# A change to a kernel

A Trainium2 kernel in Tile. Each change is traced through the code before it is run; then its result is given, and at the end why.

## The inputs

From the reference program:

~~~python
kernel_name = 'mk_perceiver_d2_seqx_r2_9e5c8c'
~~~

The reference program's inputs, by name, type and shape:

~~~text
x: float32 [8, 64, 512]
ctx_1024: float32 [8, 1601, 512]
mask_BxS2_bf1: bool [8, 1601]
L0_xattn_Wq: float32 [1024, 512]
L0_xattn_Wkv: float32 [2048, 512]
L0_xattn_Wout: float32 [512, 1024]
L0_xattn_b_out: float32 [512]
L0_attn_q_w: float32 [1024, 512]
L0_attn_k_w: float32 [256, 512]
L0_attn_v_w: float32 [256, 512]
L0_attn_o_w: float32 [512, 1024]
L0_attn_dw_r: float32 [512, 1, 7]
L0_attn_pw_r: float32 [512, 512]
L0_attn_dw_i: float32 [512, 1, 7]
L0_attn_pw_i: float32 [512, 512]
L0_attn_gate_w: float32 [512, 512]
L0_attn_alpha_raw: float32 [1]
L0_ffn_W_proj: float32 [512, 512]
L0_ffn_b_proj: float32 [512]
L0_ffn_W_gate: float32 [512, 8]
L0_ffn_W1: float32 [8, 512, 2048]
L0_ffn_b1: float32 [8, 2048]
L0_ffn_ln1_g: float32 [8, 2048]
L0_ffn_ln1_b: float32 [8, 2048]
L0_ffn_W2: float32 [8, 2048, 512]
L0_ffn_b2: float32 [8, 512]
L0_ffn_ln_g: float32 [512]
L0_ffn_ln_b: float32 [512]
L1_xattn_Wq: float32 [512, 512]
L1_xattn_bq: float32 [512]
L1_xattn_Wk: float32 [512, 512]
L1_xattn_bk: float32 [512]
L1_xattn_Wv: float32 [512, 512]
L1_xattn_bv: float32 [512]
L1_xattn_Wp: float32 [512, 512]
L1_xattn_bp: float32 [512]
L1_xattn_q_gamma: float32 [32]
L1_xattn_q_beta: float32 [32]
L1_xattn_k_gamma: float32 [32]
L1_xattn_k_beta: float32 [32]
L1_attn_Wq: float32 [512, 512]
L1_attn_Wk: float32 [512, 512]
L1_attn_Wv: float32 [512, 512]
L1_attn_u: float32 [16, 32]
L1_attn_v: float32 [16, 32]
L1_attn_Wo: float32 [512, 512]
L1_attn_bo: float32 [512]
L1_ffn_w1: float32 [2048, 512]
L1_ffn_b1: float32 [2048]
L1_ffn_w2: float32 [512, 2048]
L1_ffn_b2: float32 [512]
~~~

## The kernel

This version passes the check below. Parts that the changes do not touch are left out, as marked.

~~~python
import functools
from contextlib import ExitStack
import numpy as np
import concourse.bass as bass
import concourse.tile as tile
from concourse import mybir
from concourse.bass import ds, ts
from concourse.masks import make_identity
F32 = mybir.dt.float32
BF16 = mybir.dt.bfloat16
U8 = mybir.dt.uint8
U32 = mybir.dt.uint32
# ... lines 13 to 15 left out
PSUM = bass.MemoryType.PSUM
DRAM = bass.MemoryType.DRAM
P = 128
B, S, D = 8, 64, 512
NT = B * S // P
DC = D // P
# ... lines 22 to 28 left out
class Ctx:
    def __init__(self, tc, pool):
# ... lines 31 to 33 left out
        self.ident = pool.tile([P, P], F32, tag="ident", name="ident")
# ... lines 35 to 37 left out
    def copy(self, out, in_):
        self.turn += 1
        if self.turn % 2:
            self.nc.vector.tensor_copy(out, in_)
        else:
            self.nc.scalar.copy(out, in_)
# ... lines 44 to 60 left out
    def normalizer(self, pool, x, known=None):
        _, mv, rstd = known or self.statistics(pool, x)
# ... lines 63 to 89 left out
NK = len(KT)
# ... lines 91 to 93 left out
NPAIR = LAST // 2
# ... lines 95 to 102 left out
def l0_xattn(K, x, d, ternary):
    tc, nc = K.tc, K.nc
    with ExitStack() as es:
        wp = es.enter_context(tc.tile_pool(name="a_w", bufs=1))
        cp = es.enter_context(tc.tile_pool(name="a_ctx", bufs=NPAIR))
# ... lines 108 to 121 left out
        zp = es.enter_context(tc.tile_pool(name="a_z", bufs=1))
# ... lines 123 to 171 left out
        def piece(shape, name):
            return zp.tile([P, 1024], F32, tag="piece", name=name, bufs=2).rearrange(
                "p (a b) -> p a b", b=shape[-1]
            )
        REST = (NT - 1) * P
        def columns_of(norm, n):
            xnT = zp.tile([P, DC, REST], F32, tag="xnT", name="xnT")
            for t in range(n):
                xn = zp.tile([P, D], F32, tag="xn", name="xn")
                norm(t, xn)
                ps = ps_m.tile([P, DC, P], F32, tag="mm", name="xt_ps")
                for c in range(DC):
                    nc.tensor.transpose(ps[:, c, :], xn[:, ts(c, P)], K.ident)
                K.copy(xnT[:, :, ts(t, P)], ps)
            return xnT
        def keys_side(pair, c, wk, qT):
            for h in range(2):
                nc.tensor.matmul(
                    pair[h], lhsT=wk[ds(h * H2, H2), ts(c, P)], rhs=qT[ds(h * H2, H2), :], start=True, stop=True
                )
        def keys_side_of_rest(xnT):
            for g in range(NG):
# ... lines 194 to 197 left out
                ps = ps_m.tile([P, HALF], F32, tag="mm", name="q_ps")[:, :REST]
# ... lines 199 to 203 left out
                for c in range(DC):
                    pair = [ps_m.tile([P, HALF], F32, tag="mm", name="qk_ps")[:, :REST] for _ in range(2)]
                    keys_side(pair, c, w[:, 1, :], qT)
                    stage = zp.tile([P, B - 2, 2, S], F32, tag="stage", name="stage", bufs=2)
                    for h in range(2):
                        K.copy(stage[:, :, h, :], pair[h].rearrange("p (b q) -> p b q", q=S))
# ... lines 210 to 215 left out
        def some(n):
            for _ in range(n):
# ... lines 218 to 233 left out
        m8 = wp.tile([B * NK, P], U8, tag="m8", name="m8")
        m32 = wp.tile([B * NK, P], F32, tag="m32", name="m32")
# ... lines 236 to 238 left out
        place = [tp.tile([P, 4, 3, QH], F32, tag="pt", name="stage").rearrange("p a b q -> p (a b q)") for _ in range(2)]
        qk = wp.tile([P, DC, HALF], F32, tag="qk", name="qk")
        qT = piece([NG, P], "qT")
        def keys_side_of_first(j):
            n = j + 1
            for i in range(NG // 2):
                g = j * (NG // 2) + i
                pair = [(ps_m.tile([P, DC, 2, S], F32, tag="mm", name="qk_ps") if j else bank([P, DC, 2, S], "qk_ps")) for _ in range(2)]
                for c in range(DC):
                    keys_side([ps[:, c].rearrange("p b q -> p (b q)") for ps in pair], c, wk[:, g, :], qT[:, g, :])
                k, at = divmod((0, 4)[j] + n * i, 6)
                stage = place[k][:, ds(at * DC * P, n * DC * P)].rearrange("p (b c h q) -> p b c h q", b=n, c=DC, h=2)
                for h in range(2):
                    if j:
                        K.copy(stage[:, :, :, h, :], pair[h].rearrange("p c b q -> p b c q"))
                    else:
                        K.copy(qk[:, :, ds(g * P + h * S, S)], pair[h][:, :, 0, :])
                        K.copy(stage[:, 0, :, h, :], pair[h][:, :, 1, :])
# ... lines 257 to 261 left out
        for j in range(2):
# ... lines 263 to 273 left out
            if j == 0:
                for _ in keys_side_of_first(0):
# ... lines 276 to 279 left out
        ps = ps_m.tile([P, B * NK], F32, tag="mm", name="m_ps")
        nc.tensor.transpose(ps, m32, K.ident[: B * NK, : B * NK])
        nc.vector.tensor_scalar(
            bias.rearrange("p b k -> p (b k)"), ps, 1.0, -MASKED, ALU.subtract, ALU.mult
# ... lines 284 to 289 left out
                ternary.scales(ps_m.tile([P, 16], F32, tag="mm", name="w_ps"), ones[:, 0:1])
# ... lines 291 to 293 left out
        class Run:
            def __init__(self):
                self.before = None
            def add(self, mul, take):
# ... lines 298 to 322 left out
            def fourth(self):
                if self.before:
                    mul, take, x_, _ = self.before
# ... lines 326 to 331 left out
        class Scores:
# ... lines 333 to 335 left out
            def keep(self, out, ps):
                nc.scalar.copy(out, ps)
            p1 = u2 = p5 = keep
            def sum(self, j, n, ps, other):
                nc.vector.scalar_tensor_tensor(
                    self.s[:, self.k + j, ts(n, QH)], ps, self.bias[j], other, ALU.add, ALU.add
# ... lines 342 to 352 left out
        def scores(b, qkt, ctxT):
# ... lines 354 to 356 left out
            right = {
# ... lines 358 to 360 left out
            ps = ps_m.tile([P, HALF], F32, tag="mm", name="s_ps")
# ... lines 362 to 365 left out
            for i in range(NPAIR):
                def mul(ps, n, start, i=i):
                    for e in range(2):
                        nc.tensor.matmul(
                            ps,
                            lhsT=ctxT[i][:, Quarters.LEFT[n], ts(e, P)],
                            rhs=right[n][:, e, :],
# ... lines 373 to 376 left out
                run.add(mul, Scores(s, m, b, i))
# ... lines 378 to 380 left out
        def top_of(m):
            ps = ps_m.tile([P, 4, P], F32, tag="mm", name="m_ps")
            for i in range(4):
                nc.tensor.transpose(ps[:, i, :], m[:, ts(i, P)], K.ident)
            top = tp.tile([P, 4], F32, tag="top", name="top")
            nc.vector.tensor_reduce(top, ps, AX.X, ALU.max)
            ps = ps_m.tile([P, HALF], F32, tag="mm", name="top_ps")
            for i in range(4):
                nc.tensor.matmul(
                    ps[:, ts(i, P)], lhsT=top[:, i : i + 1].to_broadcast([P, P]), rhs=K.ident, start=True, stop=True
                )
            return ps
        def softmax(s, top):
            parts = []
            for k in (LAST, *range(0, LAST, 2)):
                n = min(2, NK - k)
                nc.vector.tensor_sub(s[:, k : k + n], s[:, k : k + n], top.unsqueeze(1).to_broadcast([P, n, HALF]))
# ... lines 398 to 413 left out
        class Mixed:
# ... lines 415 to 418 left out
            def keep(self, out, ps, h, n):
                if self.first:
                    nc.scalar.copy(out, ps)
# ... lines 422 to 427 left out
            def p5(self, out, ps):
                if self.first:
                    w = ps_m.tile([P, HALF], F32, tag="mm", name="w_ps")[:, :QH]
                    self.tail(w, 1, 1, True)
                    nc.scalar.copy(out, w)
# ... lines 433 to 445 left out
            def c21(self, ps):
                if self.first:
                    self.tail(ps, 1, 0, False)
                    nc.scalar.copy(self.of(1, 0), ps)
                else:
                    nc.vector.tensor_add(self.of(1, 0), ps, self.of(1, 0))
        def attend(half, s, soft, ctx, o):
# ... lines 453 to 457 left out
            for part, right in enumerate(parts):
                pairs = range(3 * part, 3 * part + 3)
                for m in range(2):
                    def mul(ps, n, start, m=m, pairs=pairs, right=right):
                        for i, pair in enumerate(pairs):
                            nc.tensor.matmul(
                                ps,
                                lhsT=ctx[pair][:, Quarters.LEFT[n], ts(m, P)],
                                rhs=right[n][:, i, :],
# ... lines 467 to 479 left out
                    run.add(mul, Mixed(a, m, part == 0, tail))
                    some(2 * part)
# ... lines 482 to 484 left out
            sums = ps_m.tile([P, NG // 2, S], F32, tag="mm", name="sum_ps")
            for h in range(2):
                nc.tensor.matmul(sums[ds(h * H2, H2)], lhsT=ones, rhs=total4[:, :, h, :], start=True, stop=True)
            rs = tp.tile([P, NG // 2, S], F32, tag="rs", name="rs", bufs=1)
            nc.vector.reciprocal(rs, sums)
            ps = ps_m.tile([P, NG // 2, S], F32, tag="mm", name="v_ps")
            for g in range(NG // 2):
                for c in range(DC):
                    for h in range(2):
                        nc.tensor.matmul(
                            ps[ds(h * H2, H2), g, :],
                            lhsT=wvT[:, c, ds(g * P + h * H2, H2)],
# ... lines 497 to 501 left out
        def project_out(t, o):
            ps = ps_m.tile([P, D], F32, tag="mm", name="o_ps")
            for k in range(0, NG, 3):
                n = min(3, NG - k)
                w = cp.tile([P, 7, QH], F32, tag="pair", name="wo")[:, :6, :]
# ... lines 507 to 511 left out
                nc.sync.dma_start(w, d["L0x_Wo"][ds(k * P, n * P), :].rearrange("(g p) n -> p g n", p=P))
# ... lines 513 to 515 left out
                        ps, lhsT=o[:, g].rearrange("p b q -> p (b q)"), rhs=w[:, i, :], start=g == 0, stop=g == NG - 1
                    )
            nc.vector.tensor_add(x[:, t, :], x[:, t, :], bo)
            nc.vector.tensor_add(x[:, t, :], x[:, t, :], ps)
        o = tp.tile([P, NG, 2, S], F32, tag="o", name="o", bufs=1)
        before = None
        for step in range(2 * B + 1):
            if step < 2 * B:
                b, half = divmod(step, 2)
                if step:
                    now, ctxT = queries_of(b, half), load_columns(b)
                    if half == 0:
                        nc.sync.dma_start(
                            ctxT_tail[:, :, :TAIL], d["ctxT"][b, :, LAST * P :].rearrange("(c p) n -> p c n", p=P)
                        )
                s, m = scores(b, now, ctxT)
                top = top_of(m)
                if step == 1:
                    between = keys_side_of_rest(columns_of(norm_rest, NT - 1))
            if before:
                b0, half0 = divmod(step - 1, 2)
                attend(half0, *before, load_rows(b0), o[:, :, b0 % 2, :])
                if half0 and b0 + 1 < B:
                    nc.sync.dma_start(ctx_tail[:TAIL], d["ctx"][b0 + 1, LAST * P :, :])
            if step < 2 * B:
                before = s, softmax(s, top)
            aside(step)
            if step == 3:
                some(5 * NG)
            if step and step % 4 == 0:
                project_out(step // 4 - 1, o)
                if step < 2 * B:
                    o = tp.tile([P, NG, 2, S], F32, tag="o", name="o", bufs=1)
NLOW = 4
NHIGH = 29
KS = 7
PADL = NHIGH + KS - 1
def fourier_constants():
    n = np.arange(S)
    f = np.arange(S // 2 + 1)
    ang = 2 * np.pi * ((f[:, None] * n[None, :]) % S) / S
    fwd = np.stack([np.cos(ang), -np.sin(ang)])
    w = np.where((f == 0) | (f == S // 2), 1.0, 2.0)[:, None] / S
# ... lines 559 to 577 stand in the diff
        for part in range(2):
            low[b, :, b, part] = fwd[part, :NLOW].T
            ilow[b, part, :, b] = inv[part, :NLOW]
    group = np.arange(64) // NLOW
# ... lines 582 to 624 stand in the diff
        xl = bp.tile([64, D], F32, tag="xl", name="xl")
        ps = pm.tile([P, D], F32, tag="mm", name="xl_ps")
# ... lines 627 to 640 stand in the diff
        for g in range(NG):
            for c in range(DC):
                nc.tensor.matmul(
                    ps[:, g, :], lhsT=qw[:, c, ts(g, P)], rhs=xlT[:, c, :], start=c == 0, stop=c == DC - 1
                )
# ... lines 646 to 651 stand in the diff
            for c in range(DC):
                nc.tensor.matmul(
# ... lines 654 to 684 stand in the diff
        pT = bp.tile([P, 4, P], F32, tag="pT", name="pT")
        ps = pm.tile([P, 4, P], F32, tag="mm", name="pT_ps")
# ... lines 687 to 696 stand in the diff
                ps[:64],
                lhsT=pT[:, n // 2, ds(64 * (n % 2), 64)],
                rhs=ow[:, n // 2, n % 2, :],
# ... lines 700 to 708 stand in the diff
                src = xc[:, c, part].rearrange("p t b l -> p (t b) l")
                for j in range(KS):
                    w = dw[:, c, part, j : j + 1]
                    if j == 0:
                        nc.vector.tensor_scalar_mul(y, src[:, :, ds(j, NHIGH)], w)
# ... lines 714 to 756 stand in the diff
    m = pool.tile([P, NG], F32, tag="sm_m", name="sm_m")
    rs = pool.tile([P, NG], F32, tag="sm_rs", name="sm_rs")
    nc.vector.tensor_reduce(m, s, AX.X, ALU.max)
    nc.vector.tensor_sub(s, s, m.unsqueeze(2).to_broadcast(shape))
    nc.scalar.activation(s, s, AF.Exp)
    nc.vector.tensor_reduce(m, s, AX.X, ALU.add)
    nc.vector.reciprocal(rs, m)
    return rs
def pairs_attend(K, pool, psum, s, rs, vs, e, shared):
    nc = K.nc
    pT = pool.tile([64, NG, P], F32, tag="pa_pT", name="pa_pT")
    for g in range(0, NG, 4):
        ps = psum.tile([P, 4, P], F32, tag="mm", name="pa_t")
        for i in range(4):
            nc.tensor.transpose(ps[:64, i, :], s[:, g + i, :], K.ident)
        K.copy(pT[:, ds(g, 4), :], ps[:64])
    o = pool.tile([P, NG, e], F32, tag="pa_o", name="pa_o")
    ps = psum.tile([P, NG, 64], F32, tag="mm", name="pa_ps")
    for g in range(NG):
        nc.tensor.matmul(ps[:, g, :], lhsT=pT[:, g, :], rhs=vs[g], start=True, stop=True)
    own_heads(K, o, ps, rs, e, shared)
    return o
def own_heads(K, o, ps, rs, e, shared=False):
    if shared:
        K.nc.vector.tensor_mul(o, ps, rs.unsqueeze(2).to_broadcast([P, NG, e]))
        return
    for h in range(2):
        r = ds(64 * h, 64)
        K.nc.vector.tensor_mul(
            o[r], ps[r, :, ds(e * h, e)], rs[r].unsqueeze(2).to_broadcast([64, NG, e])
        )
E_ = 8
HID = 2048
CAP = 128
def routing_constants():
    i = np.arange(P)
    return {
        "c_before": (i[:, None] < i[None, :]).astype(np.float32),
        "c_slot": np.broadcast_to(i.astype(np.float32), (P, P)),
        "c_zero": np.zeros((P, D), np.float32),
        "c_order": np.broadcast_to((E_ - np.arange(E_)).astype(np.float32), (P, NT, E_)),
    }
# ... lines 799 to 801 left out
        self.K, self.pool, self.d = K, pool, d
        self.more = None
# ... lines 804 to 827 left out
def l0_ffn(K, x, d, experts, slots, done, ahead):
    tc, nc = K.tc, K.nc
    with ExitStack() as es:
        wp = es.enter_context(tc.tile_pool(name="c_w", bufs=1))
        bp = es.enter_context(tc.tile_pool(name="c_b", bufs=1))
        lp = es.enter_context(tc.tile_pool(name="c_l", bufs=2))
        experts.more = es.enter_context(tc.tile_pool(name="c_m", bufs=experts.MORE))
        ph = es.enter_context(tc.tile_pool(name="c_psh", bufs=4, space=PSUM))
        pt = es.enter_context(tc.tile_pool(name="c_pst", bufs=2, space=PSUM))
        pm = es.enter_context(tc.tile_pool(name="c_psm", bufs=2, space=PSUM))
        def weight(name, shape, src):
            t = wp.tile(shape, F32, tag=name, name=name)
            nc.scalar.dma_start(t, src)
            return t
        wg = experts.wg
        bpj = weight("L0f_bp", [P, D], bcast_rows(d["L0f_bp"]))
        before = weight("c_before", [P, P], d["c_before"])
        slot = weight("c_slot", [P, P], d["c_slot"])
        order = weight("c_order", [P, NT, E_], d["c_order"])
        g1 = weight("L0f_g1", [P, E_, 16], d["L0f_g1"])
        be1 = weight("L0f_be1", [P, E_, 16], d["L0f_be1"])
        lg = weight("L0f_lg", [P, D], bcast_rows(d["L0f_lg"]))
        lb = weight("L0f_lb", [P, D], bcast_rows(d["L0f_lb"]))
        ones = wp.tile([P, P], F32, tag="ones", name="ones")
        nc.gpsimd.memset(ones, 1.0)
        xf = bp.tile([P, NT, D], F32, tag="xf", name="xf")
        key = bp.tile([P, NT], F32, tag="key", name="key")
        index = bp.tile([P, NT], U32, tag="index", name="index")
        with tc.tile_pool(name="c_q", bufs=1) as qp:
            wpj = experts.wpj
            xn = qp.tile([P, NT, D], F32, tag="xn", name="xn")
            xT = qp.tile([P, DC, B * S], F32, tag="xT", name="xT")
            K.layernorm(lp, x, xn)
            K.tokens_to_columns(pt, "t", xn, xT)
            for t in range(NT):
                ps = pm.tile([P, D], F32, tag="mm", name="xf_ps")
# ... lines 864 to 866 left out
            xfT = qp.tile([P, DC, B * S], F32, tag="xT", name="xfT")
            K.tokens_to_columns(pt, "t", xf, xfT)
            logit = qp.tile([P, NT, E_], F32, tag="logit", name="logit")
            ps = pm.tile([P, NT, E_], F32, tag="mm", name="logit_ps")
# ... lines 871 to 877 left out
            wide = top.unsqueeze(2).to_broadcast([P, NT, E_])
            one = qp.tile([P, NT, E_], F32, tag="one", name="one")
            nc.vector.tensor_reduce(top, logit, AX.X, ALU.max)
            nc.vector.tensor_tensor(one, logit, wide, ALU.is_equal)
            nc.vector.tensor_mul(one, one, order)
            nc.vector.tensor_reduce(top, one, AX.X, ALU.max)
            nc.vector.tensor_tensor(one, one, wide, ALU.is_equal)
            ps = pm.tile([P, NT * E_], F32, tag="mm", name="rank_ps")
            earlier = qp.tile([P, NT, E_], F32, tag="earlier", name="earlier")
# ... lines 887 to 894 left out
            nc.vector.tensor_reduce(place_in, rank, AX.X, ALU.add)
            nc.vector.tensor_scalar(top, top, -float(CAP), float(CAP * E_), ALU.mult, ALU.add)
            nc.vector.tensor_add(key, top, place_in)
            nc.vector.tensor_scalar(place_in, place_in, float(CAP), float(2 * CAP * E_), ALU.is_ge, ALU.mult)
# ... lines 899 to 905 left out
        rp = es.enter_context(tc.tile_pool(name="c_r", bufs=2))
        for t in range(NT):
            nc.gpsimd.tensor_add(x[:, t, :], x[:, t, :], lb)
        def gather(e):
            b1 = rp.tile([P, HID], F32, tag="b1", name="b1")
            b2 = rp.tile([P, D], F32, tag="b2", name="b2")
            nc.scalar.dma_start(b1, bcast_rows(d["L0f_b1"][e]))
            nc.scalar.dma_start(b2, bcast_rows(d["L0f_b2"][e]))
            tok = rp.tile([P, DC, CAP], F32, tag="tok", name="tok")
            ps = pm.tile([P, DC, CAP], F32, tag="mm", name="tok_ps")
            rows = rp.tile([P, NT, P], F32, tag="rows", name="rows")
            if e > 1:
                nc.scalar.dma_start(rows, slots[ts(e, CAP), :].rearrange("p (c n) -> p c n", n=P))
                for c in range(DC):
                    nc.tensor.transpose(ps[:, c, :], rows[:, c, :], K.ident)
            else:
                for t in range(NT):
                    nc.vector.tensor_scalar(
                        rows[:, t, :], slot, float(CAP * e), key[:, t : t + 1], ALU.add, ALU.is_equal
# ... lines 925 to 932 left out
        class Hidden:
            def __init__(self, e, got):
                self.e, (self.tok, self.b1, self.b2) = e, got
                self.w1, self.w2 = experts.held.pop(e)
                self.h = rp.tile([P, HID], F32, tag="h", name="h")
                self.st = rp.tile([P, 4, 6], F32, tag="st", name="st")
                self.hT = rp.tile([P, 16, CAP], F32, tag="hT", name="hT")
            def block(self, n):
                h = self.h[:, ts(n, 512)]
                ps = ph.tile([P, 512], F32, tag="h", name="h_ps")
# ... lines 943 to 948 left out
            def norm(self):
                mv = rp.tile([P, 2], F32, tag="mv", name="mv")
                var = rp.tile([P, 1], F32, tag="var", name="var")
                rstd = rp.tile([P, 1], F32, tag="rstd", name="rstd")
                nc.vector.bn_aggr(mv, self.st.rearrange("p n s -> p (n s)"))
                K.rsqrt(rstd, mv[:, 1:2], 1.0, EPS, var)
                nc.vector.tensor_scalar(self.h, self.h, mv[:, 0:1], rstd, ALU.subtract, ALU.mult)
            def turn(self, n):
                ps = pt.tile([P, 4, CAP], F32, tag="t", name="hT_ps")
                for i in range(4):
                    f = 4 * n + i
                    nc.tensor.transpose(ps[:, i, :], self.h[:, ts(f, P)], K.ident)
                    nc.scalar.activation(
                        self.hT[:, f, :], ps[:, i, :], AF.Gelu,
                        bias=be1[:, self.e, f : f + 1], scale=g1[:, self.e, f : f + 1],
                    )
            def out(self):
                ps = pm.tile([P, D], F32, tag="mm", name="oe_ps")
# ... lines 967 to 970 left out
                oe = rp.tile([P, D], F32, tag="oe", name="oe")
# ... lines 972 to 974 left out
        now, after = Hidden(0, gather(0)), gather(1)
# ... lines 976 to 997 left out
        o = bp.tile([P, NT, D], F32, tag="xf", name="o")
# ... lines 999 to 1005 left out
        for t in range(NT):
            _, mv, rstd = K.statistics(lp, o[:, t : t + 1, :], functools.partial(K.root, lp))
            nc.vector.scalar_tensor_tensor(o[:, t, :], o[:, t, :], mv[:, 0, 0:1], lg, ALU.subtract, ALU.mult)
            nc.vector.scalar_tensor_tensor(x[:, t, :], o[:, t, :], rstd[:, 0:1], x[:, t, :], ALU.mult, ALU.add)
DH = 32
def center_weights(K, pool, w, name):
    nc = K.nc
    for c in range(w.shape[1]):
        m = pool.tile([P, 16], F32, tag=name, name=name)
        w3 = w[:, c, :].rearrange("p (h e) -> p h e", e=DH)
        nc.vector.tensor_reduce(m, w3, AX.X, ALU.add)
        nc.vector.tensor_scalar_mul(m, m, 1.0 / DH)
        nc.vector.tensor_sub(w3, w3, m.unsqueeze(2).to_broadcast([P, 16, DH]))
class Ahead:
    def __init__(self, K, d, keys, queries):
        self.K, self.d, self.pool, self.queries = K, d, keys, queries
    def load(self):
        nc, d = self.K.nc, self.d
        def weight(pool, name, shape, src):
            t = pool.tile(shape, F32, tag=name, name=name)
            nc.sync.dma_start(t, src)
            return t
        def chunks(src):
            return src.rearrange("(c p) n -> p c n", p=P)
        self.wk = weight(self.pool, "L1x_WkT", [P, DC, D], chunks(d["L1x_WkT"]))
        self.bk = weight(self.pool, "L1x_bk", [P, DC], d["L1x_bk"])
        self.across = weight(self.pool, "c_center", [P, P], d["c_center"])
        self.wq = weight(self.queries, "L1x_WqT", [P, DC, D], chunks(d["L1x_WqT"]))
        self.bq = weight(self.queries, "L1x_bq", [P, D], bcast_rows(d["L1x_bq"]))
        self.ctxT = [
            weight(self.queries, f"ctxT{i}", [P, DC, n], chunks(d["ctxT"][0, :, k0 : k0 + n])) for i, (k0, n) in enumerate(CK[:2])
        ]
    def center(self):
        for w in self.wk, self.wq, self.bq.unsqueeze(1):
            center_weights(self.K, self.pool, w, "mean")
def scale_heads(K, pool, y):
# ... lines 1042 to 1047 left out
    nc.vector.tensor_reduce(v, sq.rearrange("p (h e) -> p h e", e=DH), AX.X, ALU.add)
    K.root(pool, r, v, 1.0 / DH, EPS, v)
    nc.vector.tensor_mul(y3, y3, r.unsqueeze(2).to_broadcast([P, 16, DH]))
CK = [(0, 384), (384, 384), (768, 384), (1152, NKV - 1152)]
def l1_xattn(K, x, d, ahead, queries_done, in_last):
    tc, nc = K.tc, K.nc
    NK = len(KT)
    with ExitStack() as es:
        ep = es.enter_context(tc.tile_pool(name="d_e", bufs=1))
        cp = es.enter_context(tc.tile_pool(name="d_c", bufs=5))
        qp = es.enter_context(tc.tile_pool(name="d_sq", bufs=4))
        vp = es.enter_context(tc.tile_pool(name="d_v", bufs=1))
        wp = es.enter_context(tc.tile_pool(name="d_w", bufs=1))
        rp = es.enter_context(tc.tile_pool(name="d_r", bufs=3))
        ps_s = es.enter_context(tc.tile_pool(name="d_ps_s", bufs=3, space=PSUM))
        ps_t = es.enter_context(tc.tile_pool(name="d_ps_t", bufs=2, space=PSUM))
        ps_m = es.enter_context(tc.tile_pool(name="d_ps_m", bufs=2, space=PSUM))
        ps_a = es.enter_context(tc.tile_pool(name="d_ps_a", bufs=1, space=PSUM))
        def weight(pool, name, shape, src):
            t = pool.tile(shape, F32, tag=name, name=name)
            nc.sync.dma_start(t, src)
            return t
        def chunked(pool, name):
            return weight(pool, name, [P, DC, D], d[name].rearrange("(c p) n -> p c n", p=P))
        def place():
            return cp.tile([P, DC, CK[-1][1]], F32, tag="ctxT", name="ctxT")
# ... lines 1074 to 1079 left out
        ctxT = [place() for _ in range(4)]
# ... lines 1081 to 1083 left out
        sel = weight(wp, "c_heads", [P, 64], d["c_heads"])
        past = weight(wp, "c_past", [P, 1], d["c_past"])
        wv = chunked(vp, "L1x_WvT")
        ln = weight(wp, "L1x_ln", [P, 4], d["L1x_ln"])
        bv = weight(wp, "L1x_bv", [P, DC], d["L1x_bv"])
        qb = wp.tile([P, DC, B, 2, S], F32, tag="qb", name="qb")
        wo = chunked(wp, "L1x_Wp")
        bo = weight(wp, "L1x_bp", [P, D], bcast_rows(d["L1x_bp"]))
# ... lines 1092 to 1102 left out
        ps = ps_t.tile([P, DC], F32, tag="t", name="bk_ps")
        nc.tensor.matmul(ps, lhsT=ahead.across, rhs=bk, start=True, stop=True)
        nc.vector.tensor_copy(bk, ps)
        def project_keys(ctxT, c, r):
            sums = None
            for i, (k0, n) in enumerate(CK):
                ps = ps_m.tile([P, D], F32, tag="mm", name="k_ps")
# ... lines 1110 to 1114 left out
                nc.scalar.activation(kT[c][:, ds(k0, n)], ps[:, :n], AF.Identity, bias=bk[:, c : c + 1], scale=1.0)
# ... lines 1116 to 1123 left out
        def deviations():
            for sq, g, r in pending:
                n = CK[2 * g + 1][1]
                ps = ps_t.tile([P, D], F32, tag="t", name="sum_ps")
                for j in range(2):
                    m = CK[2 * g + j][1]
                    nc.tensor.matmul(ps[ds(64 * j, 64), :m], lhsT=sel, rhs=sq[j][:, :m], start=True, stop=True)
                rows = last_sums if g else rp.tile([P, 384], F32, tag="sums", name="sums", bufs=2)
                nc.scalar.copy(rows[:, :384], ps[:, :384])
                if n > 384:
                    nc.scalar.copy(rows[64:, 384:n], ps[64:, 384:n])
                tiles = 4 if g else 3
                ps = ps_t.tile([P, 4, 68], F32, tag="t", name="sumT_ps")
                for t in range(tiles):
                    nc.tensor.transpose(ps[:, t, :], rows[:68, ts(t, P)], K.ident[:68, :68])
                for j in range(2):
                    at, n = 3 * (2 * g + j), tiles if j else 3
                    nc.vector.tensor_scalar(
                        r[:, at : at + n, :], ps[:, :n, ds(64 * j, 4)], 1.0 / DH, EPS, ALU.mult, ALU.add
                    )
                at, n = 6 * g, tiles + 3
# ... lines 1145 to 1148 left out
        def new_r():
            return rp.tile([P, NK, 4], F32, tag="r", name="r", bufs=8)
# ... lines 1151 to 1154 left out
        ps = ps_m.tile([P, D], F32, tag="mm", name="bo_ps")
# ... lines 1156 to 1160 left out
        with tc.tile_pool(name="d_q", bufs=1) as tq, tc.tile_pool(name="d_l", bufs=2) as lp:
            wq, bq = ahead.wq, ahead.bq
            xn = tq.tile([P, NT, D], F32, tag="xn", name="xn")
# ... lines 1164 to 1169 left out
                ps = ps_m.tile([P, D], F32, tag="mm", name="q_ps")
# ... lines 1171 to 1192 left out
        def project_values(ctxT, k):
            i = min(k // 3, 3)
            k0, kn = KT[k]
            at = k0 - CK[i][0]
            ps = ps_m.tile([P, D], F32, tag="mm", name="v_ps")
# ... lines 1198 to 1267 left out
            ps = ps_m.tile([P, D], F32, tag="mm", name="out_ps")
# ... lines 1269 to 1328 left out
def positions():
    pos = np.arange(S - 1, -1, -1, dtype=np.float32)
    inv = (1.0 / 10000.0 ** (np.arange(0, DH, 2, dtype=np.float32) / np.float32(DH))).astype(np.float32)
    ang = (pos[:, None] * inv[None, :]).astype(np.float64)
    r = np.concatenate([np.sin(ang), np.cos(ang)], axis=-1).astype(np.float32)
    of = np.arange(P) // DH % 2
# ... lines 1335 to 1338 left out
class TernaryWeights:
    PIECES = 16
    def __init__(self, K, pool, memory, d):
# ... lines 1342 to 1344 left out
        self.part = pool.tile([P, 2, 8], F32, tag="wpart", name="wpart")
# ... lines 1346 to 1400 left out
def l1_tail(K, x, d, w, known):
    tc, nc = K.tc, K.nc
    FIRST = NT - 1
    with ExitStack() as es:
        ep = es.enter_context(tc.tile_pool(name="e_e", bufs=1, reuse_waits="tile"))
        wp = es.enter_context(tc.tile_pool(name="e_w", bufs=1, reuse_waits="tile"))
        rp = es.enter_context(tc.tile_pool(name="e_r", bufs=2))
        dp = es.enter_context(tc.tile_pool(name="e_d", bufs=1, space=DRAM))
        pe = es.enter_context(tc.tile_pool(name="e_pse", bufs=3, space=PSUM))
        pm = es.enter_context(tc.tile_pool(name="e_psm", bufs=3, space=PSUM))
# ... lines 1411 to 1420 left out
        def weight(pool, name, shape, src):
            t = pool.tile(shape, F32, tag=name, name=name)
            nc.sync.dma_start(t, src)
            return t
        def chunked(t, name):
            t = t.rearrange("p (c n) -> p c n", n=D)
            nc.sync.dma_start(t, d[name].rearrange("(c p) n -> p c n", p=P))
            return t
# ... lines 1429 to 1436 left out
        class Group:
# ... lines 1438 to 1441 left out
            def turn(self):
                for i, t in enumerate(self.tiles):
                    xn = ep.tile([P, D], F32, tag="xn", name="xn")
# ... lines 1445 to 1534 left out
                ps = psum.tile([P, D], F32, tag=tag, name="v_ps")
# ... lines 1536 to 1541 left out
        def probabilities(t):
# ... lines 1543 to 1549 left out
            wide = m.unsqueeze(2).to_broadcast([P, 16, S])
# ... lines 1551 to 1560 left out
                ps = pm.tile([P, D], F32, tag="mm", name="pT_ps")
# ... lines 1562 to 1565 left out
        def attend(t, pT):
            o = [
                pm.tile([P, D], F32, tag="mm", name="o_ps").rearrange("p (c h q) -> p c h q", c=DC, h=2)
# ... lines 1569 to 1589 left out
            ps = pm.tile([P, D], F32, tag="mm", name="out_ps")
# ... lines 1591 to 1650 left out
            ps = pm.tile([P, D], F32, tag="mm", name="o2_ps")
# ... lines 1652 to 1682 left out
def program(tc, d):
    nc = tc.nc
    with tc.tile_pool(name="const", bufs=1) as cp, tc.tile_pool(name="memory", bufs=1, space=DRAM) as memory:
        K = Ctx(tc, cp)
# ... lines 1687 to 1691 left out
        with tc.tile_pool(name="experts", bufs=4) as ep:
# ... lines 1693 to 1701 left out
            ahead = Ahead(
                K, d,
                keys.enter_context(tc.tile_pool(name="keys", bufs=1, side="right")),
                queries.enter_context(tc.tile_pool(name="queries", bufs=1, side="right")),
# ... lines 1706 to 1708 left out
        with tc.tile_pool(name="early", bufs=NT - 1) as sp:
# ... lines 1710 to 1717 left out
def layout(i):
    wkv = i["L0_xattn_Wkv"]
    kw = i["L0_attn_k_w"].reshape(4, 1, 64, D)
    dw = np.stack([i["L0_attn_dw_r"][:, 0], i["L0_attn_dw_i"][:, 0]], 1)
# ... lines 1722 to 1796 left out
~~~

## The check

Each version is built for the chip and then run in the instruction-level simulator with its race detector on. The run must end, and the outputs must be finite and agree with the reference within bounds. A version can fail by a data race, a semaphore race, a deadlock, NaN or inf, wrong values, a read of memory that it has not written, or a refusal by the build. The simulator fills memory that was never written with NaN and refuses most reads of bytes that still belong to an earlier tile. Tile gives a tile its slot at its first write; tiles of one tag take their slots in the order in which the code first writes them, while other ready work may be reordered; a deadlock over slots is found when the kernel is built.

## Change 1, to the kernel above

~~~diff
--- before.py
+++ after.py
@@ -559,19 +559,17 @@
     inv = np.stack([w * np.cos(ang), -w * np.sin(ang)])
     inv[1, 0] = inv[1, S // 2] = 0.0
     conv = np.zeros((2, S, 2, 2, PADL))
-    high = np.zeros((2, S, 2, 64))
-    ihigh = np.zeros((2, 64, 2, S))
-    mean = np.zeros((2, S, 2))
-    spread = np.zeros((NT, 2, NT, 2, 64))
+    ihigh = np.zeros((2, 2, 64, 2, S))
+    mix = np.zeros((2, S, 2, S))
+    spread = np.zeros((NT, 2, NT, 64))
     for b in range(2):
         at = slice(b * NHIGH, (b + 1) * NHIGH)
         for part in range(2):
             conv[b, :, part, b, KS - 1 :] = fwd[part, NLOW:].T
-            high[b, :, part, at] = fwd[part, NLOW:].T
-            ihigh[part, at, b, :] = inv[part, NLOW:]
-            for t in range(NT):
-                spread[t, b, t, part, at] = 1.0
-        mean[b, :, b] = 1.0 / S
+            ihigh[:, part, at, b, :] = inv[part, NLOW:]
+            mix[b, :, b, :] += fwd[part, NLOW:].T @ inv[part, NLOW:]
+        for t in range(NT):
+            spread[t, b, t, at] = 1.0
     low = np.zeros((B, S, B, 2, NLOW))
     ilow = np.zeros((B, 2, NLOW, B, S))
     for b in range(B):
@@ -582,43 +580,46 @@
     apart = np.where(group[:, None] == group[None, :], 0.0, -FMAX)
     f32 = {
         "c_conv": conv.reshape(P, 4 * PADL),
-        "c_high": high.reshape(P, P),
-        "c_ihigh": ihigh.reshape(P, P),
-        "c_mean": mean.reshape(P, 2),
-        "c_spread": spread.reshape(B, NT * P),
+        "c_mix": mix.reshape(P, P),
+        "c_ihigh": ihigh.transpose(0, 2, 1, 3, 4).reshape(P, 2 * P),
+        "c_spread": spread.reshape(B, NT * 64),
         "c_low": low.reshape(NT, P, 64),
-        "c_ilow": ilow.reshape(64, B * S),
+        "c_ilow": np.pad(ilow.reshape(64, B * S), ((0, 64), (0, 0))),
         "c_apart": np.concatenate([apart, apart]),
     }
     return {k: v.astype(np.float32) for k, v in f32.items()}
 def l0_attn(K, x, d, after_loads):
     tc, nc = K.tc, K.nc
     with ExitStack() as es:
-        wp = es.enter_context(tc.tile_pool(name="b_w", bufs=1))
-        bp = es.enter_context(tc.tile_pool(name="b_b", bufs=1))
-        rp = es.enter_context(tc.tile_pool(name="b_r", bufs=2))
-        pm = es.enter_context(tc.tile_pool(name="b_ps", bufs=6, space=PSUM))
-        def weight(name, shape, src):
-            t = wp.tile(shape, F32, tag=name, name=name)
+        cp = es.enter_context(tc.tile_pool(name="b_c", bufs=1, side="right", reuse_waits="tile"))
+        wp = es.enter_context(tc.tile_pool(name="b_w", bufs=1, reuse_waits="tile"))
+        bp = es.enter_context(tc.tile_pool(name="b_b", bufs=1, reuse_waits="tile"))
+        rp = es.enter_context(tc.tile_pool(name="b_r", bufs=2, reuse_waits="tile"))
+        pm = es.enter_context(tc.tile_pool(name="b_ps", bufs=4, space=PSUM))
+        ph = es.enter_context(tc.tile_pool(name="b_psh", bufs=4, space=PSUM))
+        def weight(pool, name, shape, src):
+            t = pool.tile(shape, F32, tag=name, name=name)
             nc.sync.dma_start(t, src)
             return t
         def const(name):
             a = d[name]
-            return weight(name, list(a.shape), a)
+            return weight(cp, name, list(a.shape), a)
         def chunked(name):
             a = d[name]
-            return weight(name, [P, DC, a.shape[1]], a.rearrange("(c p) n -> p c n", p=P))
-        low = weight("c_low", [P, NT, 64], d["c_low"].rearrange("t p n -> p t n"))
-        conv, high, mean, spread = const("c_conv"), const("c_high"), const("c_mean"), const("c_spread")
-        dw = weight("L0a_dw", [P, DC, 2, KS], d["L0a_dw"])
+            return weight(wp, name, [P, DC, a.shape[1]], a.rearrange("(c p) n -> p c n", p=P))
+        low = weight(cp, "c_low", [P, NT, 64], d["c_low"].rearrange("t p n -> p t n"))
+        conv = const("c_conv")
+        dw = weight(cp, "L0a_dw", [P, DC, 2, KS], d["L0a_dw"])
         qw, kw, vw = chunked("L0a_qwT"), chunked("L0a_kwT"), chunked("L0a_vwT")
-        apart, ilow, ihigh = const("c_apart"), const("c_ilow"), const("c_ihigh")
+        apart, spread = const("c_apart"), const("c_spread")
+        gw = chunked("L0a_gwT")
+        alpha = cp.tile([64, 2], F32, tag="alpha", name="alpha")
+        raw = cp.tile([64, 1], F32, tag="alpha_raw", name="alpha_raw")
+        nc.sync.dma_start(raw, d["L0a_alpha"].unsqueeze(0).partition_broadcast(64))
+        ow = weight(wp, "L0a_ow", [P, 4, 2, D], d["L0a_ow"].rearrange("c h p n -> p c h n"))
         pw = [chunked("L0a_pwrT"), chunked("L0a_pwiT")]
-        gw = chunked("L0a_gwT")
-        ow = weight("L0a_ow", [P, 4, 2, D], d["L0a_ow"].rearrange("c h p n -> p c h n"))
-        alpha = wp.tile([64, 2], F32, tag="alpha", name="alpha")
-        raw = wp.tile([64, 1], F32, tag="alpha_raw", name="alpha_raw")
-        nc.sync.dma_start(raw, d["L0a_alpha"].unsqueeze(0).partition_broadcast(64))
+        mix, ilow = const("c_mix"), const("c_ilow")
+        ihigh = weight(cp, "c_ihigh", [P, 2, P], d["c_ihigh"].rearrange("p (r n) -> p r n", r=2))
         after_loads()
         xn = bp.tile([P, NT, D], F32, tag="xn", name="xn")
         K.layernorm(rp, x, xn)
@@ -627,14 +628,31 @@
         for t in range(NT):
             nc.tensor.matmul(ps[:64], lhsT=low[:, t, :], rhs=xn[:, t, :], start=t == 0, stop=t == NT - 1)
         nc.vector.tensor_copy(xl, ps[:64])
+        wide = [P, DC * 2 * NT * 2 * PADL]
+        xc = bp.tile(wide, F32, tag="xc", name="xc").rearrange(
+            "p (c r t b l) -> p c r t b l", c=DC, r=2, t=NT, b=2
+        )
+        def channels(c):
+            for t in range(NT):
+                ps = pm.tile([P, 2, 2, 2, PADL], F32, tag="mm", name="xc_ps")
+                for i in range(2):
+                    nc.tensor.matmul(
+                        ps[:, i].rearrange("p r b l -> p (r b l)"),
+                        lhsT=xn[:, t, ts(c + i, P)],
+                        rhs=conv,
+                        start=True,
+                        stop=True,
+                    )
+                for i in range(2):
+                    K.copy(xc[:, c + i, :, t], ps[:, i])
+        channels(0)
         xlT = bp.tile([P, DC, 64], F32, tag="xlT", name="xlT")
         ps = pm.tile([P, DC, 64], F32, tag="mm", name="xlT_ps")
         for c in range(DC):
-            for t in range(NT):
-                nc.tensor.matmul(
-                    ps[:, c, :], lhsT=xn[:, t, ts(c, P)], rhs=low[:, t, :], start=t == 0, stop=t == NT - 1
-                )
+            nc.tensor.transpose(ps[:, c, :], xl[:, ts(c, P)], K.ident[:64, :64])
         nc.vector.tensor_copy(xlT, ps)
+        mT = bp.tile([P, DC, B], F32, tag="mT", name="mT")
+        nc.vector.tensor_scalar_mul(mT, xlT.rearrange("p c (b k) -> p c b k", b=B)[:, :, :, 0], 1.0 / S)
         qb = bp.tile([P, NG, P], F32, tag="qb", name="qb")
         nc.gpsimd.memset(qb, 0.0)
         ps = pm.tile([P, NG, 64], F32, tag="mm", name="q_ps")
@@ -646,6 +664,7 @@
         for h in range(2):
             r = ds(64 * h, 64)
             nc.scalar.mul(qb[r, :, ds(64 * h, 64)], ps[r], 64**-0.5)
+        channels(2)
         kT = bp.tile([P, 4, 64], F32, tag="kT", name="kT")
         ps = pm.tile([P, 4, 64], F32, tag="mm", name="k_ps")
         for g in range(4):
@@ -654,31 +673,27 @@
                     ps[:, g, :], lhsT=kw[:, c, ts(g, P)], rhs=xlT[:, c, :], start=c == 0, stop=c == DC - 1
                 )
         nc.vector.tensor_copy(kT, ps)
-        v = bp.tile([64, 256], F32, tag="v", name="v")
-        ps = pm.tile([P, 256], F32, tag="mm", name="v_ps")
-        for c in range(DC):
-            nc.tensor.matmul(ps[:64], lhsT=xlT[:, c, :], rhs=vw[:, c, :], start=c == 0, stop=c == DC - 1)
-        nc.vector.tensor_copy(v, ps[:64])
-        xc = bp.tile([P, DC, 2, NT, 2, PADL], F32, tag="xc", name="xc")
-        for t in range(NT):
-            for c in range(0, DC, 2):
-                ps = pm.tile([P, 2, 2, 2, PADL], F32, tag="mm", name="xc_ps")
-                for i in range(2):
-                    nc.tensor.matmul(
-                        ps[:, i].rearrange("p r b l -> p (r b l)"),
-                        lhsT=xn[:, t, ts(c + i, P)],
-                        rhs=conv,
-                        start=True,
-                        stop=True,
-                    )
-                for i in range(2):
-                    K.copy(xc[:, c + i, :, t], ps[:, i])
         s = bp.tile([P, NG, 64], F32, tag="s", name="s")
         ps = pm.tile([P, NG, 64], F32, tag="mm", name="s_ps")
         for g in range(NG):
             nc.tensor.matmul(ps[:, g, :], lhsT=qb[:, g, :], rhs=kT[:, g // 2, :], start=True, stop=True)
         nc.vector.tensor_add(s, ps, apart.unsqueeze(1).to_broadcast([P, NG, 64]))
         rs = softmax_rows(K, rp, s)
+        v = bp.tile([64, 256], F32, tag="v", name="v")
+        ps = pm.tile([P, 256], F32, tag="mm", name="v_ps")
+        for c in range(DC):
+            nc.tensor.matmul(ps[:64], lhsT=xlT[:, c, :], rhs=vw[:, c, :], start=c == 0, stop=c == DC - 1)
+        nc.vector.tensor_copy(v, ps[:64])
+        gates = bp.tile([B, D], F32, tag="gates", name="gates")
+        ps = pm.tile([P, D], F32, tag="mm", name="g_ps")
+        for c in range(DC):
+            nc.tensor.matmul(ps[:B], lhsT=mT[:, c, :], rhs=gw[:, c, :], start=c == 0, stop=c == DC - 1)
+        nc.scalar.activation(gates, ps[:B], AF.Sigmoid)
+        nc.scalar.activation(alpha[:, 0:1], raw, AF.Sigmoid)
+        nc.vector.tensor_scalar(alpha[:, 1:2], alpha[:, 0:1], -1.0, 1.0, ALU.mult, ALU.add)
+        fused = bp.tile([P, D], F32, tag="fused", name="fused")
+        nc.gpsimd.memset(fused[64:], 0.0)
+        nc.vector.tensor_scalar_mul(fused[:64], xl, alpha[:, 1:2])
         p = pairs_attend(
             K, bp, pm, s, rs, [v[:, ds(64 * (g // 2), 64)] for g in range(NG)], 64, shared=True
         )
@@ -687,10 +702,6 @@
         for i in range(4):
             nc.tensor.transpose(ps[:, i, :], p[:, ts(i, 2), :].rearrange("p g e -> p (g e)"), K.ident)
         nc.vector.tensor_copy(pT, ps)
-        nc.scalar.activation(alpha[:, 0:1], raw, AF.Sigmoid)
-        nc.vector.tensor_scalar(alpha[:, 1:2], alpha[:, 0:1], -1.0, 1.0, ALU.mult, ALU.add)
-        fused = bp.tile([64, D], F32, tag="fused", name="fused")
-        nc.vector.tensor_scalar_mul(fused, xl, alpha[:, 1:2])
         ps = pm.tile([P, D], F32, tag="mm", name="a_ps")
         for n in range(8):
             nc.tensor.matmul(
@@ -700,9 +711,10 @@
                 start=n == 0,
                 stop=n == 7,
             )
-        nc.vector.scalar_tensor_tensor(fused, ps[:64], alpha[:, 0:1], fused, ALU.mult, ALU.add)
-        z = bp.tile([P, DC, NT, 2, 64], F32, tag="z", name="z")
-        nc.gpsimd.memset(z, 0.0)
+        nc.vector.scalar_tensor_tensor(fused[:64], ps[:64], alpha[:, 0:1], fused[:64], ALU.mult, ALU.add)
+        z = bp.tile([P, DC, 2, NT, 64], F32, tag="z", name="z")
+        nc.gpsimd.memset(z.rearrange("p c r t n -> p (c r t) n")[:, :, 2 * NHIGH :], 0.0)
+        hs = [[ph.tile([P, D], F32, tag="h", name="h_ps") for _ in range(2)] for _ in range(2)]
         for c in range(DC):
             for part in range(2):
                 y = rp.tile([P, B, NHIGH], F32, tag="y", name="y")
@@ -714,43 +726,37 @@
                     else:
                         nc.vector.scalar_tensor_tensor(y, src[:, :, ds(j, NHIGH)], w, y, ALU.mult, ALU.add)
                 nc.scalar.activation(
-                    z[:, c, :, part, : 2 * NHIGH], y.rearrange("p (t b) l -> p t (b l)", b=2), AF.Gelu
+                    z[:, c, part, :, : 2 * NHIGH], y.rearrange("p (t b) l -> p t (b l)", b=2), AF.Gelu
                 )
-        mT = bp.tile([P, DC, B], F32, tag="mT", name="mT")
-        ps = pm.tile([P, DC, B], F32, tag="mm", name="mT_ps")
-        for c in range(DC):
-            for t in range(NT):
-                nc.tensor.matmul(ps[:, c, ts(t, 2)], lhsT=xn[:, t, ts(c, P)], rhs=mean, start=True, stop=True)
-        nc.vector.tensor_copy(mT, ps)
-        gates = bp.tile([B, D], F32, tag="gates", name="gates")
-        ps = pm.tile([P, D], F32, tag="mm", name="g_ps")
-        for c in range(DC):
-            nc.tensor.matmul(ps[:B], lhsT=mT[:, c, :], rhs=gw[:, c, :], start=c == 0, stop=c == DC - 1)
-        nc.scalar.activation(gates, ps[:B], AF.Sigmoid)
-        for t in range(NT):
-            gate = rp.tile([P, D], F32, tag="gate", name="gate")
-            ps = pm.tile([P, D], F32, tag="mm", name="gate_ps")
-            nc.tensor.matmul(ps, lhsT=spread[:, ts(t, P)], rhs=gates, start=True, stop=True)
-            nc.scalar.copy(gate, ps)
-            ps = pm.tile([P, D], F32, tag="mm", name="h_ps")
-            for part in range(2):
-                for c in range(DC):
+                for u in range(2):
                     nc.tensor.matmul(
-                        ps[ds(64 * part, 64)],
-                        lhsT=z[:, c, t, part, :],
+                        hs[u][part],
+                        lhsT=z[:, c, part, ts(u, 2), :].rearrange("p t n -> p (t n)"),
                         rhs=pw[part][:, c, :],
                         start=c == 0,
                         stop=c == DC - 1,
                     )
-            a = rp.tile([P, D], F32, tag="a", name="a")
-            nc.vector.tensor_mul(a, ps, gate)
-            ps = pm.tile([P, D], F32, tag="mm", name="xh_ps")
-            nc.tensor.matmul(ps, lhsT=high, rhs=xn[:, t, :], start=True, stop=True)
-            nc.vector.tensor_add(a, ps, a)
-            ps = pm.tile([P, D], F32, tag="mm", name="y_ps")
-            nc.tensor.matmul(ps, lhsT=ilow[:, ts(t, P)], rhs=fused, start=True, stop=False)
-            nc.tensor.matmul(ps, lhsT=ihigh, rhs=a, start=False, stop=True)
-            nc.vector.tensor_add(x[:, t, :], x[:, t, :], ps)
+        a = bp.tile(wide, F32, tag="xc", name="a")[:, : 4 * D].rearrange("p (u r n) -> p u r n", u=2, r=2)
+        for u in range(2):
+            gate = rp.tile([P, D], F32, tag="gate", name="gate")
+            ps = pm.tile([P, D], F32, tag="mm", name="gate_ps")
+            nc.tensor.matmul(ps, lhsT=spread[:, ts(u, P)], rhs=gates, start=True, stop=True)
+            nc.scalar.copy(gate, ps)
+            for part in range(2):
+                nc.vector.tensor_mul(a[:, u, part, :], hs[u][part], gate)
+            ys = [pm.tile([P, D], F32, tag="mm", name="y_ps") for _ in range(2)]
+            for i in range(2):
+                nc.tensor.matmul(ys[i], lhsT=ilow[:, ts(2 * u + i, P)], rhs=fused, start=True, stop=False)
+            for i in range(2):
+                nc.tensor.matmul(ys[i], lhsT=mix, rhs=xn[:, 2 * u + i, :], start=False, stop=False)
+            for part in range(2):
+                for i in range(2):
+                    r = ds(64 * i, 64)
+                    nc.tensor.matmul(
+                        ys[i], lhsT=ihigh[r, part, :], rhs=a[r, u, part, :], start=False, stop=part == 1
+                    )
+            for i in range(2):
+                nc.vector.tensor_add(x[:, 2 * u + i, :], x[:, 2 * u + i, :], ys[i])
 def softmax_rows(K, pool, s):
     nc = K.nc
     shape = list(s.shape)
~~~

### Trace

1. Hunks in order.
   - Constants: `high` and `mean` go. `mix` (2,S,2,S) arrives, `ihigh` becomes (2,2,64,2,S), `spread` becomes (NT,2,NT,64), and `c_ilow` is padded to 128 rows.
   - Pools: `b_c` on the right side, four SBUF pools with `reuse_waits="tile"`, `b_ps` 6 to 4 banks, new `b_psh` with 4 banks. DMA loads are reordered.
   - `xc` is a flat tile with views, filled by `channels(0)` and `channels(2)`. `xlT` comes from transposes of `xl`, and `mT` from `xlT`.
   - `v`, `gates`, `alpha` and `fused` are moved. `fused` has 128 rows.
   - `z` has part before token tile. Four `h` accumulators are built inside the convolution loop.
   - Tail: `a` takes tag `xc`. Each `y_ps` gets four matmuls.

2. Constant shapes. S=64 gives 33 frequencies, so 4 are low and 29 high.
   - `ihigh[:, part, at, b, :]` is (2,29,64) and takes a (29,64) value by broadcast. `transpose(0, 2, 1, 3, 4)` gives (2,64,2,2,64), reshaped to 128 x 256, which fits `[P, 2, P]`.
   - `mix[b, :, b, :]` takes (64,29)@(29,64) = (64,64).
   - `spread` reshapes (4,2,4,64) to (8,256).
   - The padded `ilow` is 128 x 512. All agree with their tiles.

3. Is the algebra kept? The old path formed `ihigh.T @ (h*gate + high.T @ xn)`. The new one forms `ihigh.T @ (h*gate)` plus `mix.T @ xn`. The entry `mix[s, s']` is the sum over part and f of fwd[part,f,s]*inv[part,f,s'], exactly the product of the old two matrices, block diagonal in b. The values match up to rounding.

4. Mean. `xlT` columns follow `low.reshape(NT, P, 64)`, that is b*8 + part*4 + k. `[:, :, :, 0]` after the split b=8 picks part 0, frequency 0, whose cosine is 1, hence a plain sum over 64 positions. Times 1.0/S that is the mean, in batch order 0..7. The old `ts(t, 2)` placement gave the same order.

5. Transpose operands. `xl[:, ts(c, P)]` is [64,128], the identity is [64,64], and the output `ps[:, c, :]` is [128,64] fp32. The four outputs take 1 KiB of one bank. Nothing accumulates there, so clearing of written bits by later transposes does no harm. `xl` is written by the copy before them.

6. `channels`. For c=0 and 2, t=0..3, each `xc_ps` is 280 floats = 1120 bytes, within a bank. The two matmuls, 140 columns each, are single start/stop groups in disjoint columns. Copies write `xc[:, c+i, :, t]` of shape [P,2,2,35]. All of c=0..3 is covered before the convolution reads `xc[:, c, part]`. The last tap j=6 reads 6..34 of 35, in bounds.

7. PSUM budget. `b_ps` 4 + `b_psh` 4 = 8 banks, the whole of PSUM. Does an outer PSUM pool still live? The lines of `program` around the call are left out. The printed `l0_ffn` also opens 4+2+2 banks, and `l1_xattn` 3+2+2+1, and the printed part of `program` opens only SBUF and DRAM pools. No outer holder is visible.

8. Slots of tag `mm`, four of them. Up to the convolution each tile is written, then evacuated, before a later one needs its slot. In the tail at u=0, `gate_ps` takes one slot and is copied out, then `ys[0]` and `ys[1]` take two more. At u=1 the next three need at most the slots freed by the copy and by the `x` adds of u=0, none of which waits on u=1. There is no cycle.

9. Slots of tag `h`. Four tiles, four buffers. First writes at c=0 come as hs[0][0], hs[1][0], hs[0][1], hs[1][1]. This differs from creation order, but no slot needs to be recycled, so it cannot block.

10. Accumulation in `hs`. Each tile is a full bank with one group: start at c=0, middle c=1 and 2, stop at c=3. Interleaving runs over four separate banks, so one group's start cannot clear another's bits.

11. `z` contents. The memset covers columns 58..63 of all 32 (c,r,t) rows. Gelu writes `[P,4,58]` per (c,part). For u=1, `ts(u, 2)` takes token tiles 2 and 3, giving lhsT [128,128]. Every byte read is written, and the padding rows of h become 0.

12. Tag `xc` with one buffer. `a` first appears in `nc.vector.tensor_mul(a[:, u, part, :], hs[u][part], gate)`. That needs `xc` released, whose last readers are the Vector taps at c=3, part=1, all earlier in code and independent of `a`. The size used is 2048 of 2240 floats. For each u, both parts are written before the matmuls read them, so no stale or NaN byte is read.

13. Row alignment in the tail. Half i of `a` at u holds token tile 2u+i, rows n = b*29+l. `ihigh[r, part, :]` carries a copy in each half. Both operands start at partition 64*i, and K=64. The output column order (b,s) matches `x[:, 2u+i, :]`. The gate from `spread[:, ts(u, P)]` is batch 2t+b on the same rows.

14. Could row tiles collide? The Trainium skill's PSUM page says that writes from different row tiles of one tiling mode into one bank and quadrant raise a collision. `ys[0]` gets 64-row matmuls only from rows 0..63 and `ys[1]` only from rows 64..127, in separate banks. `ilow` uses K=128 because of the padding and `mix` by its own 128 x 128 shape, so no `ys` tile sees both half tiles. The full-array matmuls before them span all rows, and matmuls start and complete in program order by the TensorE page.

15. Zero rows of that padding. `nc.gpsimd.memset(fused[64:], 0.0)` fills 64..127. `fused[:64]` is written by the scale and then the `alpha` update. `ilow` rows 64..127 are zeros from the DMA. The product adds exactly 0.

16. Group flags of `ys`: start on `ilow`, none on `mix` and part 0, stop on part 1. The sequence is complete in each bank, and `tensor_add` follows with a tracked dependency.

17. Moved reads. `raw` is loaded before its sigmoid. `alpha[:, 1:2]` is computed before `fused[:64]`. `gw` is loaded before the gates, and `mT` before the gates. `high`, `mean` and their uses are all gone from `l0_attn`. Vector operands with two SBUF inputs all start at partition 0.

18. SBUF space. `high` 512, `mean` 8 and half of `spread` 1024 leave; `mix` 512 and 512 more for `ihigh` arrive. The two `a` buffers of 2 KiB vanish. The total falls. Whether `side="right"` nests well with the caller's pools is not printed; `keys` and `queries` already use that side, and `b_c` closes with its own stack. `reuse_waits="tile"` is also used in the printed `l1_tail`.

19. Weighing. No printed line yields a fault. The riskiest new access is the half-array accumulation into `ys[1]` from rows 64..127 after full-array matmuls; it is closed by giving each `i` its own bank and by `ilow` padded to 128 rows. Remaining doubt lies in the eight-bank budget and the pool sides in unseen callers. The forecast is a pass.

Verdict before the run: it passes the check (chance of passing: 85 in 100).

### Result

The version passed the check. It also gave the right result on a Trainium2 chip.

## Why change 1 passed

A near version failed with a data race:

~~~text
PsumBankConflict: PSUM bank conflict (core 0): PE WRITE(y_ps_9550) and the earlier PE WRITE(y_ps_9550) both use PSUM bank 2, partitions 0-31, and nothing orders them: the earlier instruction is PE instruction #3934 and engine PE is only synchronized with PE instructions through #3927. PSUM collision: two Tensor Engine matmuls from different row tiles (stationary operands at SBUF partitions 0 and 64, tiling mode 64x128) write the same PSUM bank quadrant (partitions 0-127 and 0-127) without ordering. The PE array runs different row tiles of one tiling mode concurrently; on trn2 this is NRT error 1004 (PSUM_COLLISION) at 4 or more fp32 columns per matmul and silently wrong sums at 1-2 columns.
[cut]
~~~

From that version to this one (the hunks that bear on the fault; one other is left out):

~~~diff
--- before.py
+++ after.py
@@ -585,5 +585,5 @@
         "c_spread": spread.reshape(B, NT * 64),
         "c_low": low.reshape(NT, P, 64),
-        "c_ilow": ilow.reshape(64, B * S),
+        "c_ilow": np.pad(ilow.reshape(64, B * S), ((0, 64), (0, 0))),
         "c_apart": np.concatenate([apart, apart]),
     }
@@ -692,6 +692,7 @@
         nc.scalar.activation(alpha[:, 0:1], raw, AF.Sigmoid)
         nc.vector.tensor_scalar(alpha[:, 1:2], alpha[:, 0:1], -1.0, 1.0, ALU.mult, ALU.add)
-        fused = bp.tile([64, D], F32, tag="fused", name="fused")
-        nc.vector.tensor_scalar_mul(fused, xl, alpha[:, 1:2])
+        fused = bp.tile([P, D], F32, tag="fused", name="fused")
+        nc.gpsimd.memset(fused[64:], 0.0)
+        nc.vector.tensor_scalar_mul(fused[:64], xl, alpha[:, 1:2])
         p = pairs_attend(
             K, bp, pm, s, rs, [v[:, ds(64 * (g // 2), 64)] for g in range(NG)], 64, shared=True
@@ -744,14 +745,17 @@
             for part in range(2):
                 nc.vector.tensor_mul(a[:, u, part, :], hs[u][part], gate)
-        for t in range(NT):
-            ps = pm.tile([P, D], F32, tag="mm", name="y_ps")
-            r = ds(64 * (t % 2), 64)
-            nc.tensor.matmul(ps, lhsT=mix, rhs=xn[:, t, :], start=True, stop=False)
-            nc.tensor.matmul(ps, lhsT=ilow[:, ts(t, P)], rhs=fused, start=False, stop=False)
+            ys = [pm.tile([P, D], F32, tag="mm", name="y_ps") for _ in range(2)]
+            for i in range(2):
+                nc.tensor.matmul(ys[i], lhsT=ilow[:, ts(2 * u + i, P)], rhs=fused, start=True, stop=False)
+            for i in range(2):
+                nc.tensor.matmul(ys[i], lhsT=mix, rhs=xn[:, 2 * u + i, :], start=False, stop=False)
             for part in range(2):
-                nc.tensor.matmul(
-                    ps, lhsT=ihigh[r, part, :], rhs=a[r, t // 2, part, :], start=False, stop=part == 1
-                )
-            nc.vector.tensor_add(x[:, t, :], x[:, t, :], ps)
+                for i in range(2):
+                    r = ds(64 * i, 64)
+                    nc.tensor.matmul(
+                        ys[i], lhsT=ihigh[r, part, :], rhs=a[r, u, part, :], start=False, stop=part == 1
+                    )
+            for i in range(2):
+                nc.vector.tensor_add(x[:, 2 * u + i, :], x[:, 2 * u + i, :], ys[i])
 def softmax_rows(K, pool, s):
     nc = K.nc
~~~

The place most likely to break is the tail, where half of `a` is contracted from rows 64 to 127 into a `y_ps` bank that other matmuls also write. The deciding rule is in the message and on the Trainium skill's PSUM page: matmuls from different row tiles of one tiling mode must not write one bank and quadrant unordered.

In the near version `fused` was `[64, D]` and `c_ilow` had 64 rows. The `ilow` matmul was therefore a 64-row tile at partition 0. For odd t, `r = ds(64 * (t % 2), 64)` then put the `ihigh` matmul in the tile at partition 64, in the same bank. The message reports stationary operands at partitions 0 and 64, mode 64x128. The pair is likely `ilow` and the first `ihigh` of an odd t, since the message prints no operand names.

The passing version pads `ilow` with `((0, 64), (0, 0))` and zeroes `fused[64:]`, so that matmul uses all 128 rows. The 64-row matmuls into `ys[i]` then all use `r = ds(64 * i, 64)`, one row tile per bank. The new order, with `ilow` ahead of `mix`, was not tested apart from the padding (not run).

The trace in hindsight. The forecast was right. Step 14 decided it: each `ys[i]` meets only one half-array row tile, and `ilow` runs with K=128 because of the padding. Step 15 closes the padding's own risk, the contents of rows 64 to 127. Steps 7 and 18 rested on left-out lines for the eight PSUM banks and the right-side pools; the build and simulator pass settles both, and the correct result on the chip agrees.

To carry over. When matmuls with K of 64 or less join an accumulation group, list the start partition and row count of every matmul into that bank, and check that no two that write one quadrant without ordering are different row tiles of one tiling mode. Where an operand is zero-padded to full height to avoid this, check that both operands' added rows are written.
